# Spreading the per-batch value-projection products over the first attention batch, with new PSUM banks and semaphore waits

A Trainium2 kernel in raw Bass, reviewed for correctness before it was run.

## The reference

~~~python
import numpy as np
import jax
import jax.numpy as jnp
def _softmax(x, axis=-1):
    return jax.nn.softmax(x, axis=axis)
def _gelu(x):
    return jax.nn.gelu(x, approximate=True)
def _silu(x):
    return jax.nn.silu(x)
def _sigmoid(x):
    return jax.nn.sigmoid(x)
def _layernorm(x, axis=-1, eps=1e-05):
    m = jnp.mean(x, axis=axis, keepdims=True)
    v = jnp.var(x, axis=axis, keepdims=True)
    return (x - m) / jnp.sqrt(v + eps)
def _scatter_add(tgt, idx, src, axis=0):
    return tgt.at[idx].add(src)
def _segment_sum(src, seg, n):
    return jax.ops.segment_sum(src, seg, n)
kernel_name = 'mk_flamingo_gated_d1_seqx_r4_84fd6c'
def setup_inputs(seed: int=0):
    np.random.seed(seed)
    _w = jnp.asarray
    def _rec_inputs():
        import jax
        import jax.numpy as jnp
        _rk = jax.random.key(seed)
        x = -0.0003929 + 0.9999 * jax.random.normal(jax.random.fold_in(_rk, 1), (4, 1024, 256), jnp.float32)
        _lenS = 1024 - jax.random.randint(jax.random.fold_in(_rk, 7), (4,), 0, max(1, 1024 // 4) + 1, jnp.int32)
        _lenS2 = 77 - jax.random.randint(jax.random.fold_in(_rk, 8), (4,), 0, max(1, 77 // 4) + 1, jnp.int32)
        _ctx_768P = jax.random.normal(jax.random.fold_in(_rk, 11), (4, 16, 192), jnp.float32)
        _ctx_768c = jax.random.dirichlet(jax.random.fold_in(_rk, 511), 0.3 * jnp.ones((16,), jnp.float32), (4, 77))
        _ctx_768t = jnp.einsum('bsk,bkd->bsd', _ctx_768c, _ctx_768P)
        _ctx_768t = _ctx_768t * jax.lax.rsqrt(jnp.mean(jnp.square(_ctx_768t)) + 1e-12) * 0.953939
        ctx_768 = -7.36909e-05 + 0.999899 * (_ctx_768t + 0.3 * jax.random.normal(jax.random.fold_in(_rk, 611), (4, 77, 192), jnp.float32))
        _g = jax.random.normal(jax.random.fold_in(_rk, 9001), (2, 1), jnp.float32)
        _g = jnp.sign(_g) * jnp.maximum(jnp.abs(_g), 1.0) + (_g == 0) * 1.0
        g_xattn = _g[0]
        g_ffn = _g[1]
        return (x, ctx_768, g_xattn, g_ffn)
    x, ctx_768, g_xattn, g_ffn = _rec_inputs()
    def _L0_xattn_setup():
        import jax, jax.numpy as jnp
        import numpy as np
        EPS = 1e-05
        def layernorm(x, g, b):
            mu = jnp.mean(x, axis=-1, keepdims=True)
            var = jnp.mean(jnp.square(x - mu), axis=-1, keepdims=True)
            return (x - mu) * jax.lax.rsqrt(var + EPS) * g + b
        key = jax.random.key(seed)
        ks = jax.random.split(key, 12)
        B, L1, L2 = (8, 512, 512)
        D1, D2, E = (256, 192, 256)
        s1, s2, se = (D1 ** (-0.5), D2 ** (-0.5), E ** (-0.5))
        return {'modality1': jax.random.normal(ks[0], (B, L1, D1), jnp.float32), 'modality2': jax.random.normal(ks[1], (B, L2, D2), jnp.float32), 'ln1_g': jnp.ones((D1,), jnp.float32), 'ln1_b': jnp.zeros((D1,), jnp.float32), 'ln2_g': jnp.ones((D2,), jnp.float32), 'ln2_b': jnp.zeros((D2,), jnp.float32), 'Wq': jax.random.normal(ks[2], (D1, E), jnp.float32) * s1, 'bq': jax.random.normal(ks[3], (E,), jnp.float32) * 0.01, 'Wk': jax.random.normal(ks[4], (D2, E), jnp.float32) * s2, 'bk': jax.random.normal(ks[5], (E,), jnp.float32) * 0.01, 'Wv': jax.random.normal(ks[6], (D2, E), jnp.float32) * s2, 'bv': jax.random.normal(ks[7], (E,), jnp.float32) * 0.01, 'Wo': jax.random.normal(ks[8], (E, D1), jnp.float32) * se, 'bo': jax.random.normal(ks[9], (D1,), jnp.float32) * 0.01}
    _L0_xattn_all = _L0_xattn_setup()
    _L0_xattn_in = {k: v for k, v in _L0_xattn_all.items() if k in ('ln1_g', 'ln1_b', 'ln2_g', 'ln2_b', 'Wq', 'bq', 'Wk', 'bk', 'Wv', 'bv', 'Wo', 'bo')}
    del _L0_xattn_all
    def _L0_ffn_setup():
        import jax, jax.numpy as jnp
        import numpy as np
        B, S, D, H, E = (2, 512, 256, 1024, 8)
        TOP_K = 2
        key = jax.random.key(seed)
        ks = jax.random.split(key, 5)
        scale = 0.02
        return {'x': jax.random.normal(ks[0], (B, S, D), dtype=jnp.float32), 'gate_w': jax.random.normal(ks[1], (D, E), dtype=jnp.float32) * scale, 'gate_b': jnp.zeros((E,), dtype=jnp.float32), 'w1': jax.random.normal(ks[2], (E, D, H), dtype=jnp.float32) * scale, 'b1': jnp.zeros((E, H), dtype=jnp.float32), 'w2': jax.random.normal(ks[3], (E, H, D), dtype=jnp.float32) * scale, 'b2': jnp.zeros((E, D), dtype=jnp.float32)}
    _L0_ffn_all = _L0_ffn_setup()
    _L0_ffn_in = {k: v for k, v in _L0_ffn_all.items() if k in ('gate_w', 'gate_b', 'w1', 'b1', 'w2', 'b2')}
    del _L0_ffn_all
    return {'x': x, 'ctx_768': ctx_768, 'g_xattn': g_xattn, 'g_ffn': g_ffn, 'L0_xattn_ln1_g': _L0_xattn_in['ln1_g'], 'L0_xattn_ln1_b': _L0_xattn_in['ln1_b'], 'L0_xattn_ln2_g': _L0_xattn_in['ln2_g'], 'L0_xattn_ln2_b': _L0_xattn_in['ln2_b'], 'L0_xattn_Wq': _L0_xattn_in['Wq'], 'L0_xattn_bq': _L0_xattn_in['bq'], 'L0_xattn_Wk': _L0_xattn_in['Wk'], 'L0_xattn_bk': _L0_xattn_in['bk'], 'L0_xattn_Wv': _L0_xattn_in['Wv'], 'L0_xattn_bv': _L0_xattn_in['bv'], 'L0_xattn_Wo': _L0_xattn_in['Wo'], 'L0_xattn_bo': _L0_xattn_in['bo'], 'L0_ffn_gate_w': _L0_ffn_in['gate_w'], 'L0_ffn_gate_b': _L0_ffn_in['gate_b'], 'L0_ffn_w1': _L0_ffn_in['w1'], 'L0_ffn_b1': _L0_ffn_in['b1'], 'L0_ffn_w2': _L0_ffn_in['w2'], 'L0_ffn_b2': _L0_ffn_in['b2']}
def reference(x, ctx_768, g_xattn, g_ffn, L0_xattn_ln1_g, L0_xattn_ln1_b, L0_xattn_ln2_g, L0_xattn_ln2_b, L0_xattn_Wq, L0_xattn_bq, L0_xattn_Wk, L0_xattn_bk, L0_xattn_Wv, L0_xattn_bv, L0_xattn_Wo, L0_xattn_bo, L0_ffn_gate_w, L0_ffn_gate_b, L0_ffn_w1, L0_ffn_b1, L0_ffn_w2, L0_ffn_b2):
    import jax
    import jax.numpy as jnp
    def _L0_xattn_ref(modality1, modality2, ln1_g, ln1_b, ln2_g, ln2_b, Wq, bq, Wk, bk, Wv, bv, Wo, bo):
        import jax, jax.numpy as jnp
        import numpy as np
        EPS = 1e-05
        def layernorm(x, g, b):
            mu = jnp.mean(x, axis=-1, keepdims=True)
            var = jnp.mean(jnp.square(x - mu), axis=-1, keepdims=True)
            return (x - mu) * jax.lax.rsqrt(var + EPS) * g + b
        E = Wq.shape[1]
        scaling = E ** (-0.5)
        x1 = layernorm(modality1, ln1_g, ln1_b)
        x2 = layernorm(modality2, ln2_g, ln2_b)
        q = x1 @ Wq + bq
        k = x2 @ Wk + bk
        v = x2 @ Wv + bv
        scores = jnp.einsum('bqe,bke->bqk', q, k) * scaling
        attn = jax.nn.softmax(scores, axis=-1)
        ctx = jnp.einsum('bqk,bke->bqe', attn, v)
        return ctx @ Wo + bo
    def _L0_ffn_ref(x, gate_w, gate_b, w1, b1, w2, b2):
        import jax, jax.numpy as jnp
        import numpy as np
        B, S, D, H, E = (2, 512, 256, 1024, 8)
        TOP_K = 2
        gate_logits = jnp.einsum('bsd,de->bse', x, gate_w) + gate_b
        gate_weights = jax.nn.softmax(gate_logits, axis=-1)
        topk_values, topk_indices = jax.lax.top_k(gate_weights, TOP_K)
        hidden = jax.nn.relu(jnp.einsum('bsd,edh->bseh', x, w1) + b1)
        expert_out = jnp.einsum('bseh,ehd->bsed', hidden, w2) + b2
        sel = jnp.take_along_axis(expert_out, topk_indices[..., None], axis=2)
        return jnp.sum(topk_values[..., None] * sel, axis=2)
    x = x + jnp.tanh(g_xattn[0]) * _L0_xattn_ref(_layernorm(x, axis=-1), ctx_768, L0_xattn_ln1_g, L0_xattn_ln1_b, L0_xattn_ln2_g, L0_xattn_ln2_b, L0_xattn_Wq, L0_xattn_bq, L0_xattn_Wk, L0_xattn_bk, L0_xattn_Wv, L0_xattn_bv, L0_xattn_Wo, L0_xattn_bo)
    x = x + jnp.tanh(g_ffn[0]) * _L0_ffn_ref(_layernorm(x, axis=-1), L0_ffn_gate_w, L0_ffn_gate_b, L0_ffn_w1, L0_ffn_b1, L0_ffn_w2, L0_ffn_b2)
    return x
_drawn_inputs = setup_inputs
def setup_inputs(seed=0):
    import zlib
    import numpy as np
    out = dict(_drawn_inputs(seed))
    spreads = {'L0_xattn_ln1_g': (1.0, 0.2),
     'L0_xattn_ln1_b': (0.0, 0.489),
     'L0_xattn_ln2_g': (1.0, 0.2),
     'L0_xattn_ln2_b': (0.0, 0.1),
     'L0_ffn_gate_b': (0.0, 0.361),
     'L0_ffn_b1': (0.0, 0.789),
     'L0_ffn_b2': (0.0, 0.358)}
    factors = {'L0_xattn_bq': 34.138, 'L0_xattn_bk': 64.0, 'L0_xattn_bv': 8.0, 'L0_xattn_bo': 7.398}
    for name, (base, spread) in spreads.items():
        noise = np.random.default_rng([zlib.crc32(name.encode()), seed]).standard_normal(out[name].shape)
        drawn = base * np.exp(spread * noise) if base else spread * noise
        out[name] = jnp.asarray(drawn.astype(out[name].dtype))
    for name, factor in factors.items():
        out[name] = (out[name] * factor).astype(out[name].dtype)
    return out
~~~

## The kernel before

This version passed the check below.

Parts that the change does not touch are left out, as marked.

~~~python
import concourse.bass as bass
from concourse import mybir
from contextlib import ExitStack
def gated_attention_and_routed_experts(
    nc, x, ctx_768, g_xattn, g_ffn, ln1_g, ln1_b, ln2_g, ln2_b, Wq, bq, Wk, bk, Wv, bv, Wo, bo,
    gate_w, gate_b, w1, b1, w2, b2, out,
):
    F32, F16, I32, U32 = mybir.dt.float32, mybir.dt.float16, mybir.dt.int32, mybir.dt.uint32
    U8 = mybir.dt.uint8
    ALU = mybir.AluOpType
    ACT = mybir.ActivationFunctionType
    AX = mybir.AxisListType
    ds = bass.ds
    P = 128
    B, L, D = x.shape
    _, LC, DC = ctx_768.shape
    E, _, H = w1.shape
    KO = 2
    T = L // P
    NT = B * T
    ND = D // P
    NH = H // P
    NC = B * LC
    DC2 = DC - P
    N = B * L
    S = (KO * N + E * (P - 1)) // P
    FULL = [max(0, -(-(KO * L * (b + 1) - E * (P - 1)) // P)) for b in range(B)]
    GC, TC = D, D + E
    XW = D + E + 1
    EPS = 1e-5
    SCALE = float(Wq.shape[1]) ** -0.5
    EB = 2
    NB = 2
    AT = {2: 1, 3: 17}
    CNT = {1: 0, 2: 14, 3: 30}
    DX, LX = D + E, LC + E
    U = 4
    NHB = NH // 2
    NA = 4 * NH + 2 * NH
    W0 = 16512
    part_bytes = 2 * E * ND * H
    part_at = [W0 + k * part_bytes + (2 * (P - 1) if k < 2 else 0) for k in range(4)]
    assert ND == 2 and N == 4096 and LC <= P and NC <= 512 and S <= P and 2 * ND * H == N
    xs = nc.dram_tensor("xs", (E * N + P, XW), F32, kind="Internal").ap()
    with ExitStack() as ctx:
        def sb(name, shape, dt=F32):
            return ctx.enter_context(nc.sbuf_tensor(name, shape, dt))
        def sem(name):
            return ctx.enter_context(nc.semaphore(name))
        hid = ctx.enter_context(nc.psum_tensor("hid", [P, 2 * H], F32))
        bank = [hid[:, i * 512:(i + 1) * 512] for i in range(4)]
        bank += [ctx.enter_context(nc.psum_tensor(f"bank{i}", [P, 512], F32)) for i in range(4, 8)]
# ... lines 53 to 56 left out
        RAW = ND * H + NH * D
# ... lines 58 to 60 left out
        def carve(n, dt=F32):
            words = n if dt == F32 else n // 2
            a = pool0[:, off[0]:off[0] + words]
            off[0] += words
            return a if dt == F32 else a.bitcast(dt)
        xg = [carve(XW) for _ in range(U)]
        xTh = [carve(2 * ND * P, F16) for _ in range(2)]
# ... lines 68 to 96 left out
        gates_in = sb("gates_in", [P, 2])
        tg = sb("tg", [P, 2])
        ln1c = sb("ln1c", [P, 2 * ND])
        ln1s = sb("ln1s", [P, ND])
# ... lines 101 to 114 left out
        KT = [scr(NC), scr(NC)]
# ... lines 116 to 122 left out
        VT = [sc2[:, 4 * D:4 * D + NC], sc2[:, 4 * D + NC:4 * D + 2 * NC]]
        sc3 = w1h[:, (E - EB) * ND * H:E * ND * H].bitcast(F32)
        Wq_s = sc3[:, 0:ND * D].rearrange("p (c d) -> p c d", c=ND)
        so = ND * D
        Wo_s = sc3[:, so:so + ND * DX].rearrange("p (c d) -> p c d", c=ND)
        so += ND * DX
        ln2r = sc3[:, so:so + 2 * DC].rearrange("p (c d) -> p c d", c=2)
        so += 2 * DC
        bor = sc3[:, so:so + DX]
        so += DX
        b1row = sc3[0:E * NH, so:so + P]
        assert so + P <= EB * ND * H // 2
# ... lines 135 to 146 left out
        KQ = [sb(f"KQ{c}", [P, B, LX]) for c in range(ND)]
        cst = sb("cst", [P, NC])
        VO = sb("VO", [P, B * DX])
        adr = VO[96:97, 0:E * NA].bitcast(I32).rearrange("p (e n) -> p e n", e=E)
        xb = [sb(f"xb{i}", [P, T, DX]) for i in range(2)]
        xext = sb("xext", [P, T, XW])
        pr = [sb(f"pr{i}", [P, LC]) for i in range(4)]
# ... lines 154 to 247 left out
        s_b1k = sem("s_b1k")
        s_tanh = sem("s_tanh")
        s_ln1 = sem("s_ln1")
        s_cst2 = sem("s_cst2")
# ... lines 252 to 263 left out
        s_vt = sem("s_vt")
        s_vtc = sem("s_vtc")
        s_u = sem("s_u")
        s_woT = sem("s_woT")
# ... lines 268 to 270 left out
        s_wog = sem("s_wog")
        s_wogc = sem("s_wogc")
        s_km = sem("s_km")
        s_kmc = sem("s_kmc")
# ... lines 275 to 277 left out
        s_cp = sem("s_cp")
        s_cc = sem("s_cc")
        s_vo = sem("s_vo")
        s_voc = sem("s_voc")
        s_vob = sem("s_vob")
        s_st = sem("s_st")
        s_mv = sem("s_mv")
# ... lines 285 to 344 left out
        g_ix = sem("g_ix")
        g_T = sem("g_T")
        g_xT = sem("g_xT")
        g_mm1 = sem("g_mm1")
        g_tb = sem("g_tb")
        g_hb = sem("g_hb")
        g_hh = sem("g_hh")
        g_hl = sem("g_hl")
        g_mm2 = sem("g_mm2")
        g_y1 = sem("g_y1")
        g_q = sem("g_q")
        g_y2 = sem("g_y2")
        g_out = sem("g_out")
        s_raw = [sem(f"s_raw{k}") for k in range(6)]
        g_xg = [sem(f"g_xg{u}") for u in range(U)]
        def tile_tokens(ap, b):
            return ap[ds(b * L, L), :].rearrange("(p i) d -> p i d", p=P)
        x_rows = x.rearrange("b l d -> (b l) d")
        out_rows = out.rearrange("b l d -> (b l) d")
        w1_v = w1.rearrange("e (c p) h -> p (e c) h", p=P)
        w2_v = w2.rearrange("e (c p) d -> p (e c) d", p=P)
        def turned(b, i):
            return bank[i % 2 if b < NB else 7][:, 0:ND * P]
        def scored(b, i):
            return bank[2 + i % 2 if b < NB else 6][:, 0:LX]
        def prob_T(b, i):
            return bank[4 if b < NB else 6][0:LC, 0:P]
        def attended(b, i):
            return bank[5 + i % 2 if b < NB else 7][:, 0:DX]
        vo_bank = [0, 1, 4, 5]
        placed = bank[7][:, 0:T * E].rearrange("p (t e) -> p t e", t=T)
        counted = bank[7][:, 0:E]
        turned_row = bank[7][0:1, P:2 * P]
        ranked = bank[7][:, 2 * P:2 * P + 2 * E].rearrange("p (j e) -> p j e", j=2)
        turned_x = bank[5][:, 0:ND * P].bitcast(F16)
        summed = bank[4][:, 0:D]
        def hi_turn(e, j):
            if e < E - EB:
                return 2 * e + j + 1
            return 2 * (E - EB) + ((1, 3), (2, 4))[e - (E - EB)][j]
        def tile_at(j):
            return [j] if 0 <= j < T else []
        def attention_steps(s):
            return [(b, s - AT[b]) for b in range(NB, B) if 0 <= s - AT[b] <= 14]
        def round_of(s):
            for b in range(B):
                if s < FULL[b]:
                    return b
            return B
        def slots_of(r):
            return slice(FULL[r - 1] if r else 0, FULL[r] if r < B else S)
        block = ctx.enter_context(nc.Block())
        @block.sync
        def _(sp):
            def row(ap, n):
                return ap.rearrange("(a n) -> a n", a=1).to_broadcast([P, n])
            sp.dma_start(ctx_s[0:LC, :, :], ctx_768.rearrange("b l d -> l b d")).then_inc(s_ctx, 16)
            sp.dma_start(ln2r[:, 0, :], row(ln2_g, DC)).then_inc(s_ctx, 16)
            sp.dma_start(ln2r[:, 1, :], row(ln2_b, DC)).then_inc(s_ctx, 16)
            for j, g in enumerate((g_xattn, g_ffn)):
                sp.dma_start(gates_in[:, j:j + 1], row(g, 1)).then_inc(s_small, 16)
            sp.dma_start(bor[:, 0:D], row(bo, D)).then_inc(s_small, 16)
            sp.dma_start(gbr[:], row(gate_b, E)).then_inc(s_small, 16)
            with nc.allow_non_contiguous_dma(reason="columns of small vectors"):
# ... lines 409 to 434 left out
            sp.dma_start(xs[E * N:E * N + P, :], xext[:, 0, :]).then_inc(s_zst, 16)
            sp.wait_ge(s_voc, B)
            sp.wait_ge(s_cc, 1)
            load_expert(4)
            load_expert(5)
# ... lines 440 to 477 left out
        def _(pool):
# ... lines 479 to 517 left out
            def scatter_rows(b, first, last):
                for n in range(first, last):
# ... lines 520 to 526 left out
                    g.indirect_dma_start(out=xs, out_offset=bass.IndirectOffsetOnAxis(ap=dest[:, n:n + 1], axis=0),
                                         in_=xext[:, i, :], in_offset=None).then_inc(s_scat, 16)
            def pad_rows():
                pool.wait_ge(s_scat, B * KO * T * 16)
# ... lines 531 to 534 left out
            def scatter_pads(n):
# ... lines 536 to 539 left out
                g.indirect_dma_start(out=xs, out_offset=bass.IndirectOffsetOnAxis(ap=pad_i[:, n:n + 1], axis=0),
                                     in_=xext[:, j, :], in_offset=None, bounds_check=E * N - 1,
                                     oob_is_err=False).then_inc(s_pads, 16)
            def root_1(b):
# ... lines 544 to 556 left out
            def token_ids(b):
                if b:
                    pool.wait_ge(s_scat, b * KO * T * 16)
                else:
                    pool.wait_ge(s_zst, 16)
                g.tensor_copy(xext[:, :, TC].bitcast(I32), tok[:, b * T:(b + 1) * T]).then_inc(s_tok, 1)
# ... lines 563 to 592 left out
            def scatter(s):
# ... lines 594 to 598 left out
                g.indirect_dma_start(out=out_rows,
                                     out_offset=bass.IndirectOffsetOnAxis(ap=idx[s % U][:, 0:1], axis=0),
                                     in_=y2[s % 3], in_offset=None, compute_op=ALU.add).then_inc(g_out, 16)
            index(0)
            index(1)
# ... lines 604 to 631 left out
        def _(act):
# ... lines 633 to 644 left out
            act.wait_ge(s_small, 16 * 10)
            a.activation(tg[:], gates_in[:], ACT.Tanh).then_inc(s_tanh, 1)
            a.mul(ln1s[:], ln1c[:, 0:ND], SCALE).then_inc(s_ln1, 1)
            act.wait_ge(s_ln1, 1)
# ... lines 649 to 666 left out
            def hi_part(e, j):
                k = raw_of[e]
                act.wait_ge(s_scl, e // 2 + 1)
                if e >= E - 2 * EB:
                    act.wait_ge(s_lo, (3 if e < E - EB else 5) + j)
                wh, src = ((w1h, raw_1[k]), (w2h, raw_2[k]))[j]
                a.activation(wh[:, ds(e * ND * H, ND * H)], src, ACT.Copy,
# ... lines 674 to 681 left out
            for c in range(ND):
                act.wait_ge(s_vt, c + 1)
                a.activation(VT[c], bank[2 + c][:, 0:NC], ACT.Identity, bias=bvc[:, c:c + 1]).then_inc(s_vtc, 1)
            for c in range(ND):
                act.wait_ge(s_kq, c + 1)
# ... lines 687 to 690 left out
            act.wait_ge(s_cp, 1)
            a.mul(cst[:], bank[6][:, 0:NC], SCALE).then_inc(s_cc, 1)
            square(2, 0)
            def rows_copy(b, i):
# ... lines 695 to 707 left out
            def high_rows(b, first, last):
                act.wait_ge(s_xn, b * T + last)
                if b:
                    act.wait_ge(s_scat, b * KO * T * 16)
                else:
                    act.wait_ge(s_zst, 16)
                a.copy(xe16[:, first:last, 0:D], xb[b % 2][:, first:last, 0:D]).then_inc(s_x16h, last - first)
# ... lines 715 to 844 left out
        def _(dve):
# ... lines 846 to 854 left out
            dve.wait_ge(s_const, 16)
            v.tensor_scalar(rs2[0:LC, :], mv2[0:LC, :, 1], EPS, None, ALU.add).then_inc(s_mv2, 1)
            dve.wait_ge(s_rs2, 1)
            for b in range(B):
# ... lines 859 to 866 left out
            def scales_start(p):
                dve.wait_ge(s_nrm, p + 1)
                if p:
                    dve.wait_ge(s_bnd, 2 * p)
                v.tensor_copy(nrm[:].rearrange("p e k -> p (e k)"), bank[7 if p else 3][:, 0:6]).then_inc(s_nrmc, 1)
            def scales(p):
                e = slice(2 * p, 2 * p + 2)
# ... lines 874 to 877 left out
                dve.wait_ge(s_bnd, 2 * p + 2)
                v.tensor_scalar(sclr[:], bnd[:], 1e-15, None, ALU.max).then_inc(s_bnd2, 1)
                dve.wait_ge(s_bnd2, p + 1)
                v.tensor_scalar(bnd2[:], sclr[:].bitcast(I32), 0x7F800000, None, ALU.bitwise_and).then_inc(s_msb, 1)
                dve.wait_ge(s_msb, p + 1)
                v.reciprocal(sclr[:], bnd2[:].bitcast(F32)).then_inc(s_sclr, 1)
                dve.wait_ge(s_sclr, p + 1)
                v.tensor_scalar(scl[:, e, 0], sclr[:, :, 0], 2.0 ** 14, None, ALU.mult)
                v.tensor_scalar(scl[:, e, 1], sclr[:, :, 1], 2.0 ** 13, None, ALU.mult).then_inc(s_scl, 1)
                dve.wait_ge(s_scl, p + 1)
                v.tensor_tensor(gg[:, e], scl[:, e, 0], scl[:, e, 1], ALU.mult).then_inc(s_gg, 1)
# ... lines 889 to 904 left out
            def lo_parts(e):
                lo_part(e, 0)
                lo_part(e, 1)
            def stats_1(b, first, last):
                if first == 0:
                    dve.wait_ge(s_x[b % 2], (b // 2 + 1) * 16)
                for i in range(first, last):
                    v.bn_stats(st[b % 2][:, i, :], xb[b % 2][:, i, 0:D]).then_inc(s_st, 1)
            def mean_1(b):
                dve.wait_ge(s_st, (b + 1) * T)
                v.memset(tick[:], 0)
                for i in range(T):
                    v.bn_aggr(mv[b % 2][:, i, :], st[b % 2][:, i, :]).then_inc(s_mv, 1)
                dve.wait_ge(s_mv, (b + 1) * T)
                v.tensor_scalar(vv[b % 2][:], mv[b % 2][:, :, 1], 1.0 + EPS, EPS * EPS, ALU.mult, ALU.add).then_inc(s_vv, 1)
            stats_1(0, 0, T)
            mean_1(0)
            dve.wait_ge(s_small, 16 * 10)
            dve.wait_ge(s_u, 1)
            v.tensor_tensor(uq[:], bank[7][:, 0:ND], bqc[:], ALU.add).then_inc(s_uc, 1)
            v.scalar_tensor_tensor(gw_s[:], bank[7][:, 8:8 + E].rearrange("p (a e) -> p a e", a=1).to_broadcast([P, ND, E]),
                                   -1.0 / D, gw_s[:], ALU.mult, ALU.add).then_inc(s_gwc, 1)
            dve.wait_ge(s_gwc, 1)
            for c in range(ND):
                v.tensor_copy(KQ[c][:, :, LC:LX], gw_s[:, c:c + 1, :].to_broadcast([P, B, E])).then_inc(s_gkq, 1)
            dve.wait_ge(s_b1c, 1)
            v.tensor_copy(b1s[:], b1raw[:]).then_inc(s_b1k, 1)
            dve.wait_ge(s_wog, 1)
            v.tensor_copy(Wo_s[:, :, D:DX], bank[7][:, 32:32 + ND * E].rearrange("p (c e) -> p c e", c=ND)).then_inc(s_wogc, 1)
            v.tensor_copy(bor[:, D:DX], bank[7][:, 64:64 + E]).then_inc(s_wogc, 1)
            dve.wait_ge(s_km, 1)
            for c in range(ND):
                v.scalar_tensor_tensor(KQ[c][:, :, 0:LC], bank[7][:, 0:NC].rearrange("p (b n) -> p b n", b=B), -1.0 / D,
                                       KQ[c][:, :, 0:LC], ALU.mult, ALU.add).then_inc(s_kmc, 1)
            scales_start(0)
            dve.wait_ge(s_tanh, 1)
            dve.wait_ge(s_wogc, 2)
            for b in range(B):
                dve.wait_ge(s_vo, b + 1)
                v.tensor_tensor(VO[0:LC, b * DX:(b + 1) * DX], bank[vo_bank[b]][0:LC, 0:DX], bor[0:LC, :], ALU.add).then_inc(s_voc, 1)
            dve.wait_ge(s_voc, B)
            v.tensor_scalar(VO[0:LC, :], VO[0:LC, :], tg[0:LC, 0:1], None, ALU.mult).then_inc(s_vob, 1)
            scales(0)
            stats_1(1, 0, T)
            mean_1(1)
            seg_n = [0]
            def seg_step(ins):
                seg_n[0] += 1
                ins.then_inc(s_seg, 1)
            def seg_wait():
                dve.wait_ge(s_seg, seg_n[0])
            def segments_1(old, new):
                seg_step(v.tensor_tensor(seg_d[:], new[:], old[:], ALU.subtract))
                seg_wait()
                seg_step(v.tensor_tensor(seg_c[:], incl[:], seg_d[:].rearrange("p (a e) -> p a e", a=1).to_broadcast([P, E, E]),
                                         ALU.mult))
                seg_wait()
                seg_step(v.tensor_reduce(seg_e[:], seg_c[:], AX.X, ALU.add))
                seg_wait()
                seg_step(v.scalar_tensor_tensor(seg_b[:], seg_e[:], total[:, 0:1], seg_d[:], ALU.add, ALU.subtract))
                seg_wait()
                seg_step(v.tensor_tensor(seg_u[:], old[:], seg_b[:], ALU.subtract))
                seg_step(v.tensor_tensor(total[:], total[:], seg_e[:, E - 1:E], ALU.add))
            def segments_2():
                seg_wait()
                seg_step(v.scalar_tensor_tensor(seg_r[:, 1:E + 1], seg_u[:], float(P), rows_e[:], ALU.mult, ALU.add))
                seg_wait()
                seg_step(v.tensor_tensor(seg_s[:], seg_r[:, 1:E + 1], seg_r[:, 0:E], ALU.subtract))
                seg_wait()
                seg_step(v.scalar_tensor_tensor(seg_t[:], seg_b[:], slot[:, 0:1], seg_s[:], ALU.is_le, ALU.mult))
                seg_step(v.tensor_copy(seg_r[:, 0:1], seg_r[:, E:E + 1]))
                seg_wait()
                seg_step(v.tensor_reduce(seg_x[:], seg_t[:], AX.X, ALU.add))
                seg_wait()
                seg_step(v.tensor_tensor(slot_off[:], slot_off[:], seg_x[:], ALU.add))
                seg_wait()
            def counts_1(r):
# ... lines 982 to 984 left out
                seg_wait()
                seg_step(v.tensor_scalar(ntj[:], nti[:], P.bit_length() - 1, None, ALU.arith_shift_right))
                seg_wait()
                seg_step(v.tensor_copy(seg_f[r % 2][:], ntj[:]))
# ... lines 989 to 995 left out
            def partials_1():
                r = B
                dve.wait_ge(s_rowT, r)
                seg_step(v.tensor_scalar(nti[:], nti[:], P - 1, None, ALU.add))
                seg_wait()
                seg_step(v.tensor_scalar(ntj[:], nti[:], P.bit_length() - 1, None, ALU.arith_shift_right))
                seg_wait()
                seg_step(v.tensor_copy(seg_f[r % 2][:], ntj[:]))
                seg_wait()
                segments_1(seg_f[(r + 1) % 2], seg_f[r % 2])
            def partials_2():
# ... lines 1007 to 1014 left out
                seg_wait()
                v.tensor_scalar(slot_row[:], slot_row[:], float(E * N), None, ALU.min).then_inc(s_row, 1)
            def tables(r):
                at = slots_of(r)
                dve.wait_ge(s_rowT, r + 1)
                v.tensor_copy(row_tab[:, at], turned_row[:, at]).then_inc(s_tab, 1)
                dve.wait_ge(s_tab, 3 * r + 1)
                v.tensor_scalar(exp_tab[:, at], row_tab[:, at], N.bit_length() - 1, None,
                                ALU.arith_shift_right).then_inc(s_rtab, 1)
                dve.wait_ge(s_rtab, 2 * r + 1)
                v.tensor_scalar(exp_tab[:, at], exp_tab[:, at], E - 1, None, ALU.min).then_inc(s_rtab, 1)
                dve.wait_ge(s_rtab, 2 * r + 2)
                v.tensor_scalar(at_tab[:, at], exp_tab[:, at], NA, None, ALU.mult).then_inc(s_tab, 2)
            def pads():
                full, ceil = seg_f[(B - 1) % 2], seg_f[B % 2]
# ... lines 1030 to 1035 left out
                def per_e(ap):
                    return ap[:].rearrange("p (a e) -> p a e", a=1).to_broadcast([P, 2, E])
                step(v.tensor_scalar(pad_full[:], full[:], float(P), None, ALU.mult))
                step(v.tensor_scalar(pad_ceil[:], ceil[:], float(P), None, ALU.mult))
                done()
                step(v.tensor_tensor(pad_c[:], pos_last[:], per_e(pad_full), ALU.is_ge))
# ... lines 1042 to 1047 left out
            def pads_place():
# ... lines 1049 to 1063 left out
                step(v.tensor_tensor(pad_o[:], pad_o[:], pad_c[:], ALU.mult))
                step(v.tensor_scalar(pad_a[:], pad_a[:], -float(2 * E * N), None, ALU.add))
                done()
                step(v.tensor_tensor(pad_a[:], pad_a[:], pad_o[:], ALU.mult))
                done()
                v.tensor_scalar(pad_i[:].rearrange("p (j e) -> p j e", j=2), pad_a[:], float(2 * E * N), None,
                                ALU.add).then_inc(s_padi, 1)
            def score_in(b, i):
                dve.wait_ge(s_sc, b * T + i + 1)
                if i == 0:
                    dve.wait_ge(s_rs, b + 1)
                    dve.wait_ge(s_cc, 1)
                if b * T + i >= 4:
                    dve.wait_ge(s_p2, b * T + i - 3)
                o = scored(b, i)
                v.scalar_tensor_tensor(pr[i % 4][:], o[:, 0:LC], rs[b % 2][:, i:i + 1], cst[:, ds(b * LC, LC)], ALU.mult, ALU.add)
                v.tensor_copy(xb[b % 2][:, i, D:DX], o[:, LC:LX]).then_inc(s_si, 1)
                dve.wait_ge(s_si, b * T + i + 1)
                v.tensor_reduce(nms[:, i:i + 1], pr[i % 4][:], AX.X, ALU.max, negate=True).then_inc(s_nm, 1)
# ... lines 1083 to 1099 left out
            def mean_2(b):
# ... lines 1101 to 1104 left out
                dve.wait_ge(s_mv3, (b + 1) * T)
                v.tensor_scalar(vv[b % 2][:], mv[b % 2][:, :, 1], EPS, None, ALU.add).then_inc(s_vv3, 1)
            def rows_norm_2(b, first, last):
                dve.wait_ge(s_rs3, b + 1)
# ... lines 1109 to 1117 left out
            def choose_1(b):
                dve.wait_ge(s_rs3, b + 1)
                v.tensor_tensor(lgd[:], xb[b % 2][:, :, D:DX], rs[b % 2][:].rearrange("p (t a) -> p t a", a=1).to_broadcast([P, T, E]),
                                ALU.mult).then_inc(s_lga, 1)
                dve.wait_ge(s_lga, b + 1)
# ... lines 1123 to 1145 left out
            def gates(b):
# ... lines 1147 to 1151 left out
                dve.wait_ge(s_gr, b + 1)
                v.tensor_scalar(gr[:], gr[:], tg[:, 1:2], None, ALU.mult).then_inc(s_gtg, 1)
                dve.wait_ge(s_gtg, b + 1)
                dve.wait_ge(s_ge, b + 1)
                if b:
                    dve.wait_ge(s_scat, b * KO * T * 16)
                else:
                    dve.wait_ge(s_zst, 16)
                v.tensor_tensor(xext[:, :, GC:TC], ge[:], gr[:].rearrange("p (t a) -> p t a", a=1).to_broadcast([P, T, E]),
                                ALU.mult).then_inc(s_gx, 1)
            def places(b):
                dve.wait_ge(s_pos, b + 1)
                for k in range(KO):
                    v.tensor_tensor(ohp[:, k * T:(k + 1) * T, :], oh[:, k, :, :], placed, ALU.mult).then_inc(s_ohp, 1)
                if b == B - 1:
                    v.tensor_copy(pos_last[:], placed[:, T - 2:T, :]).then_inc(s_posl, 1)
                dve.wait_ge(s_ohp, 2 * (b + 1))
                v.tensor_reduce(lp[:], ohp[:], AX.X, ALU.add).then_inc(s_lp, 1)
                v.tensor_reduce(msum[:], msk[:].rearrange("p t e -> p e t"), AX.X, ALU.add).then_inc(s_msum, 1)
                dve.wait_ge(s_lp, b + 1)
                if b:
                    dve.wait_ge(s_scat, b * KO * T * 16)
                v.scalar_tensor_tensor(dest[:], ixf[:].rearrange("p k t -> p (k t)"), float(N), lp[:], ALU.mult,
                                       ALU.add).then_inc(s_dest, 1)
                dve.wait_ge(s_msum, b + 1)
                v.tensor_tensor(macc[:], macc[:], msum[:], ALU.add).then_inc(s_macc, 1)
            def tile_of(b, k):
                for i in tile_at(k - 4):
                    row_sums(b, i, i + 1)
                    residual(b, i)
                for i in tile_at(k - 5):
                    stats_2(b, i, i + 1)
                for i in tile_at(k - 1):
                    score_in(b, i)
            for k in range(T + 5):
                tile_of(0, k)
                if k in (1, 2):
                    lo_part(0, k - 1)
                if k in (3, 5):
                    lo_part(1, k // 2 - 1)
                if k == 9:
                    scales_start(1)
                if k == 10:
                    scales(1)
            mean_2(0)
            lo_part(2, 0)
            choose_1(0)
            choose_2(0)
            gates(0)
            places(0)
            rows_norm_2(0, T // 2, T)
            lo_part(3, 0)
            lo_part(3, 1)
            for k in range(T + 5):
                tile_of(1, k)
                if k == 1:
                    scales_start(2)
                    low_rows(0, 0, T)
                    scales(2)
                if k in (2, 3):
                    lo_part(4, k - 2)
                if k == 4:
                    counts_1(0)
                if k in (5, 6):
                    lo_part(5, k - 5)
                if k == 6:
                    counts_2()
                if k == 8:
                    tables(0)
                if k == 9:
# ... lines 1222 to 1254 left out
            def attention_end(s):
                for b, j in attention_steps(s):
                    if j in (0, 1):
                        stats_1(b, j * T // 2, (j + 1) * T // 2)
                    if j == 1:
                        mean_1(b)
                    if j == 11:
                        choose_1(b)
# ... lines 1263 to 1332 left out
        def _(pe):
# ... lines 1334 to 1381 left out
            def norms(p):
                pe.wait_ge(s_ssq, 2 * p + 2)
                if p:
                    pe.wait_ge(s_nrmc, p)
                else:
                    pe.wait_ge(s_vtc, ND)
                t.matmul(bank[7 if p else 3][:, 0:6], ones[:], ssq[:, 2 * p:2 * p + 2, :].rearrange("p e k -> p (e k)"),
                         start=True, stop=True).then_inc(s_nrm, 1)
            pe.wait_ge(s_gwc, 1)
            pe.wait_ge(s_uc, 1)
            for kc in range(ND):
                for c in range(ND):
                    t.matmul(bank[7][:, 32 + kc * E:32 + (kc + 1) * E], WoT[:, c, kc * P:(kc + 1) * P], gw_s[:, c, :],
                             start=c == 0, stop=c == ND - 1)
            for c in range(ND):
                mm = t.matmul(bank[7][:, 64:64 + E], boc[:, c:c + 1].to_broadcast([P, P]), gw_s[:, c, :],
                              start=c == 0, stop=c == ND - 1)
            mm.then_inc(s_wog, 1)
            pe.wait_ge(s_uc, 1)
            pe.wait_ge(s_b1c, 1)
            for ec in range(ND):
                mm = t.matmul(bank[6][:, 0:NC], uq[:, ec:ec + 1].to_broadcast([P, P]), KT[ec], start=ec == 0, stop=ec == ND - 1)
            mm.then_inc(s_cp, 1)
            pe.wait_ge(s_wogc, 2)
            pe.wait_ge(s_kqc, ND)
            for c in range(ND):
                mm = t.matmul(bank[7][:, 0:NC].rearrange("p (b n) -> p b n", b=B), ones[:], KQ[c][:, :, 0:LC],
                              start=c == 0, stop=c == ND - 1)
            mm.then_inc(s_km, 1)
            norms(0)
            pe.wait_ge(s_vtc, ND)
            for b in range(B):
                for ec in range(ND):
                    mm = t.matmul(bank[vo_bank[b]][0:LC, 0:DX], VT[ec][:, b * LC:(b + 1) * LC], Wo_s[:, ec, :],
                                  start=ec == 0, stop=ec == ND - 1)
                mm.then_inc(s_vo, 1)
            pe.wait_ge(s_cc, 1)
            pe.wait_ge(s_voc, B)
            pe.wait_ge(s_kmc, ND)
            pe.wait_ge(s_nrmc, 1)
            def count(r):
                pe.wait_ge(s_macc, r + 1)
                pe.wait_ge(s_nrmc, 4 if r else 3)
                if r:
                    pe.wait_ge(s_tab, 3 * r)
                t.matmul(counted, ones16[:], macc[:], start=True, stop=True).then_inc(s_cnt, 1)
            def turn_table(r):
                pe.wait_ge(s_row, r + 1)
                t.matmul(turned_row, slot_row[:, 0:1], ident[:], start=True, stop=True).then_inc(s_rowT, 1)
            def rank_pads():
                pe.wait_ge(s_padc, 1)
                o = ranked
                t.matmul(o, before16[:], pad_c16[:], start=True, stop=False)
                t.matmul(o[:, 1:2, :], ones16[:], pad_c16[:, 0:1, :], start=False, stop=True).then_inc(s_rank, 1)
            def turn(b, i):
                pe.wait_ge(s_x[b % 2], (b // 2 + 1) * 16)
                if b < NB:
                    if b * T + i >= 2:
                        pe.wait_ge(s_xT, b * T + i - 1)
                    if (b, i) == (1, 0):
                        pe.wait_ge(s_restc, 4)
                elif i == 0:
                    pe.wait_ge(s_nrmc, 4)
                    pe.wait_ge(s_ohp, 2 * b)
                    pe.wait_ge(s_tab, 3 * b - 2)
                else:
                    pe.wait_ge(s_x1, b * T + i - 1)
                for c in range(ND):
                    mm = t.transpose(turned(b, i)[:, c * P:(c + 1) * P], xb[b % 2][:, i, c * P:(c + 1) * P], ident[:])
                mm.then_inc(s_t1, 1)
            def scores(b, i):
                pe.wait_ge(s_xT, b * T + i + 1)
                if b < NB:
                    if b * T + i >= 2:
                        pe.wait_ge(s_si, b * T + i - 1)
                elif b * T + i > NB * T:
                    pe.wait_ge(s_prT, b * T + i)
                else:
                    pe.wait_ge(s_x1, b * T)
                o = scored(b, i)
                for c in range(ND):
                    mm = t.matmul(o, xT[i % 2][:, c, :], KQ[c][:, b, :], start=c == 0, stop=c == ND - 1)
                mm.then_inc(s_sc, 1)
            def turn_prob(b, i):
                pe.wait_ge(s_pr, b * T + i + 1)
                if b < NB and b * T + i:
                    pe.wait_ge(s_prT, b * T + i)
                t.transpose(prob_T(b, i), pr[i % 4][:], ident[:]).then_inc(s_p2, 1)
            def attend(b, i):
                pe.wait_ge(s_prT, b * T + i + 1)
                if b < NB:
                    if b * T + i >= 2:
                        pe.wait_ge(s_x1, b * T + i - 1)
                    else:
                        pe.wait_ge(s_vob, 1)
                else:
                    pe.wait_ge(s_xT, b * T + min(i + 2, T))
                t.matmul(attended(b, i), prT[i % 2][0:LC, :], VO[0:LC, ds(b * DX, DX)], start=True,
                         stop=True).then_inc(s_o, 1)
            def lo_raw(b):
                e = by_pe[b]
                pe.wait_ge(s_xT, (b + 1) * T)
                pe.wait_ge(s_si, (b + 1) * T)
                pe.wait_ge(s_diag, 2 * b + 2)
                for j in range(4):
                    t.matmul(bank[j], diag, raw_2[raw_of[e]][:, j * 512:(j + 1) * 512], start=True, stop=False)
            def lo_rest(b):
                e = by_pe[b]
                pe.wait_ge(s_hi1, hi_turn(e, 1))
                for j in range(4):
                    t.matmul(bank[j], minus16, w2h[:, ds(e * NH * D + j * 512, 512)], start=False,
                             stop=True).then_inc(s_rest, 1)
            def position(b):
                pe.wait_ge(s_m16, b + 1)
                pe.wait_ge(s_x1, (b + 1) * T)
                pe.wait_ge(s_nrmc, (2, 4, 4, 4)[b])
                if b:
                    pe.wait_ge(s_macc, b)
                    pe.wait_ge(s_tab, 3 * b - 2)
                t.matmul(placed, before16[:], msk16[:], start=True, stop=False)
                for j in range(1, T):
                    t.matmul(placed[:, j:T, :], ones16[:], msk16[:, 0:T - j, :], start=False, stop=False)
                t.matmul(placed, ones16[:], macc[:].rearrange("p (a e) -> p a e", a=1).to_broadcast([P, T, E]),
                         start=False, stop=True).then_inc(s_pos, 1)
            def tile_of(b, k):
                for i in tile_at(k):
                    turn(b, i)
                for i in tile_at(k - 1):
                    scores(b, i)
                for i in tile_at(k - 2):
                    turn_prob(b, i)
                for i in tile_at(k - 3):
                    attend(b, i)
            for k in range(T + 3):
                tile_of(0, k)
                if k == 8:
                    norms(1)
            lo_raw(0)
            lo_rest(0)
            position(0)
            for k in range(T + 3):
                tile_of(1, k)
                if k == 0:
                    pe.wait_ge(s_ohp, 2)
                    norms(2)
                if k == 2:
                    count(0)
                if k == 6:
                    turn_table(0)
                if k == 8:
                    pe.wait_ge(s_tab, 1)
                    norms(3)
            lo_raw(1)
            lo_rest(1)
            def attention_mid(s):
                for b, j in attention_steps(s):
                    for i in tile_at(j - 3):
                        turn_prob(b, i)
                    for i in tile_at(j - 2):
                        turn(b, i)
            def attention_end(s):
                for b, j in attention_steps(s):
                    for i in tile_at(j - 2):
                        scores(b, i)
                    for i in tile_at(j - 3):
                        attend(b, i)
# ... lines 1548 to 1571 left out
            def part(k, s, n):
                lo = part_at[k]
                size = 2 * P if k < 2 else 2 * D
                val = pe.snap(adr_of[s, n], donate=True, min_val=lo, max_val=lo + part_bytes - size,
                              guaranteed_mod_val=lo % size, out_of_modulus=size)
# ... lines 1577 to 1588 left out
            def hidden(s):
                pe.wait_ge(g_xT, s + 1)
                xt = xTh[s % 2]
                for c in range(NH):
# ... lines 1593 to 1599 left out
                    for dc in range(ND):
                        wh, wl = (part(k, s, (c * ND + dc) * 2 + k) for k in range(2))
                        xhl, xh = xt[:, 2 * dc * P:2 * (dc + 1) * P], xt[:, 2 * dc * P:(2 * dc + 1) * P]
                        if dc == 0:
                            t.matmul(o, wh, xhl, start=True, stop=False)
                            t.matmul(o[:, 0:P], wl, xh, start=False, stop=False)
                        else:
                            t.matmul(o[:, 0:P], wl, xh, start=False, stop=False)
                            mm = t.matmul(o, wh, xhl, start=False, stop=True)
# ... lines 1609 to 1642 left out
            for s in range(S):
# ... lines 1644 to 1647 left out
                if s + 1 < S:
                    hidden(s + 1)
                else:
                    load_adr(s, 4 * NH)
                attention_mid(s)
                output(s)
                attention_end(s)
_INS = ['x', 'ctx_768', 'g_xattn', 'g_ffn', 'L0_xattn_ln1_g', 'L0_xattn_ln1_b', 'L0_xattn_ln2_g', 'L0_xattn_ln2_b',
        'L0_xattn_Wq', 'L0_xattn_bq', 'L0_xattn_Wk', 'L0_xattn_bk', 'L0_xattn_Wv', 'L0_xattn_bv', 'L0_xattn_Wo',
        'L0_xattn_bo', 'L0_ffn_gate_w', 'L0_ffn_gate_b', 'L0_ffn_w1', 'L0_ffn_b1', 'L0_ffn_w2', 'L0_ffn_b2']
_OUTS = [((4, 1024, 256), 'float32')]
def kernel(**inputs):
# ... lines 1660 to 1665 left out
    for name in _INS:
        a = _np.ascontiguousarray(inputs[name])
        arrays[f"in_{name}_dram"] = a
        args.append(nc.dram_tensor(f"in_{name}_dram", a.shape, _mybir.dt.from_np(a.dtype), kind="ExternalInput").ap())
    for i, (shape, dtype) in enumerate(_OUTS):
        dt = _mybir.dt.from_np(_np.dtype(dtype))
        args.append(nc.dram_tensor(f"out_{i}_dram", shape, dt, kind="ExternalOutput").ap())
# ... lines 1673 to 1677 left out
~~~

## The change

The products of V with the output projection for all four batches used to run as one block before attention began, and PE and DVE both waited for all of them. This version computes only batch 0 up front, in bank 5, and places batches 1 to 3 between the tile steps of batch 0, in banks 6 and 7, which are idle at those steps. The tanh gate is applied to the bias row once, so that each batch needs a single fused multiply-add out of PSUM. The layer-norm statistics of batch 1 move into the later steps of the same loop.

~~~diff
--- before.py
+++ after.py
@@ -370,9 +370,9 @@
         def prob_T(b, i):
             return bank[4 if b < NB else 6][0:LC, 0:P]
         def attended(b, i):
             return bank[5 + i % 2 if b < NB else 7][:, 0:DX]
-        vo_bank = [0, 1, 4, 5]
+        vo_bank = [5, 6, 7, 7]
         placed = bank[7][:, 0:T * E].rearrange("p (t e) -> p t e", t=T)
         counted = bank[7][:, 0:E]
         turned_row = bank[7][0:1, P:2 * P]
         ranked = bank[7][:, 2 * P:2 * P + 2 * E].rearrange("p (j e) -> p j e", j=2)
@@ -931,23 +931,23 @@
             v.tensor_copy(b1s[:], b1raw[:]).then_inc(s_b1k, 1)
             dve.wait_ge(s_wog, 1)
             v.tensor_copy(Wo_s[:, :, D:DX], bank[7][:, 32:32 + ND * E].rearrange("p (c e) -> p c e", c=ND)).then_inc(s_wogc, 1)
             v.tensor_copy(bor[:, D:DX], bank[7][:, 64:64 + E]).then_inc(s_wogc, 1)
+            dve.wait_ge(s_tanh, 1)
+            dve.wait_ge(s_wogc, 2)
+            v.tensor_scalar(bor[0:LC, :], bor[0:LC, :], tg[0:LC, 0:1], None, ALU.mult).then_inc(s_vob, 1)
             dve.wait_ge(s_km, 1)
             for c in range(ND):
                 v.scalar_tensor_tensor(KQ[c][:, :, 0:LC], bank[7][:, 0:NC].rearrange("p (b n) -> p b n", b=B), -1.0 / D,
                                        KQ[c][:, :, 0:LC], ALU.mult, ALU.add).then_inc(s_kmc, 1)
             scales_start(0)
-            dve.wait_ge(s_tanh, 1)
-            dve.wait_ge(s_wogc, 2)
-            for b in range(B):
+            def values(b):
+                dve.wait_ge(s_vob, 1)
                 dve.wait_ge(s_vo, b + 1)
-                v.tensor_tensor(VO[0:LC, b * DX:(b + 1) * DX], bank[vo_bank[b]][0:LC, 0:DX], bor[0:LC, :], ALU.add).then_inc(s_voc, 1)
-            dve.wait_ge(s_voc, B)
-            v.tensor_scalar(VO[0:LC, :], VO[0:LC, :], tg[0:LC, 0:1], None, ALU.mult).then_inc(s_vob, 1)
+                v.scalar_tensor_tensor(VO[0:LC, b * DX:(b + 1) * DX], bank[vo_bank[b]][0:LC, 0:DX], tg[0:LC, 0:1], bor[0:LC, :],
+                                       ALU.mult, ALU.add).then_inc(s_voc, 1)
+            values(0)
             scales(0)
-            stats_1(1, 0, T)
-            mean_1(1)
             seg_n = [0]
             def seg_step(ins):
                 seg_n[0] += 1
                 ins.then_inc(s_seg, 1)
@@ -1188,8 +1188,14 @@
                 if k in (1, 2):
                     lo_part(0, k - 1)
                 if k in (3, 5):
                     lo_part(1, k // 2 - 1)
+                if k in (3, 4, 6):
+                    values((k + 1) // 2 if k < 6 else 3)
+                if k in (7, 8):
+                    stats_1(1, (k - 7) * T // 2, (k - 6) * T // 2)
+                if k == 8:
+                    mean_1(1)
                 if k == 9:
                     scales_start(1)
                 if k == 10:
                     scales(1)
@@ -1408,16 +1414,20 @@
                 mm = t.matmul(bank[7][:, 0:NC].rearrange("p (b n) -> p b n", b=B), ones[:], KQ[c][:, :, 0:LC],
                               start=c == 0, stop=c == ND - 1)
             mm.then_inc(s_km, 1)
             norms(0)
-            pe.wait_ge(s_vtc, ND)
-            for b in range(B):
+            def values(b):
+                if b == 0:
+                    pe.wait_ge(s_vtc, ND)
+                if b == 1:
+                    pe.wait_ge(s_cc, 1)
+                if b == B - 1:
+                    pe.wait_ge(s_voc, b)
                 for ec in range(ND):
                     mm = t.matmul(bank[vo_bank[b]][0:LC, 0:DX], VT[ec][:, b * LC:(b + 1) * LC], Wo_s[:, ec, :],
                                   start=ec == 0, stop=ec == ND - 1)
                 mm.then_inc(s_vo, 1)
-            pe.wait_ge(s_cc, 1)
-            pe.wait_ge(s_voc, B)
+            values(0)
             pe.wait_ge(s_kmc, ND)
             pe.wait_ge(s_nrmc, 1)
             def count(r):
                 pe.wait_ge(s_macc, r + 1)
@@ -1472,9 +1482,9 @@
                 if b < NB:
                     if b * T + i >= 2:
                         pe.wait_ge(s_x1, b * T + i - 1)
                     else:
-                        pe.wait_ge(s_vob, 1)
+                        pe.wait_ge(s_voc, i + 1)
                 else:
                     pe.wait_ge(s_xT, b * T + min(i + 2, T))
                 t.matmul(attended(b, i), prT[i % 2][0:LC, :], VO[0:LC, ds(b * DX, DX)], start=True,
                          stop=True).then_inc(s_o, 1)
@@ -1513,9 +1523,12 @@
                 for i in tile_at(k - 3):
                     attend(b, i)
             for k in range(T + 3):
                 tile_of(0, k)
+                if k in (2, 3, 5):
+                    values((k + 1) // 2)
                 if k == 8:
+                    pe.wait_ge(s_voc, B)
                     norms(1)
             lo_raw(0)
             lo_rest(0)
             position(0)
~~~

## The check

The check is the build for the chip, then a run in the instruction-level simulator with its race detector on. The run must end, and the outputs must be finite and agree with the reference within bounds. The ways it can end:

A. it passes
B. a data race: two accesses to the same memory (SBUF, PSUM or DRAM) that nothing orders, a PSUM bank conflict among them
C. a semaphore race: a wait that different increments can meet, or an increment or clear that is not ordered with a wait and can change what the wait sees
D. deadlock or hang: instructions wait on each other for ever, whether the build finds the cycle, the simulator stops, or the run times out
E. NaN or inf turns up in an output or on the way
F. wrong values: finite, but they differ from the reference by more than the check allows
G. a read of memory that was never written or still holds another tile's data, or an access out of bounds
H. the build refuses the kernel: no space, an operand or instruction that the hardware rules do not allow, or a check of the builder such as low-precision accumulation
I. the chip stops the program with an error

## The review, before the run

**DVE batch indices (least trusted).** PE and DVE must each handle batches 0, 1, 2 and 3 once.

- PE runs `values(0)`, then `if k in (2, 3, 5): values((k + 1) // 2)`. This gives 3//2 = 1, 4//2 = 2 and 6//2 = 3, which is correct.
- DVE runs `values(0)`, then `if k in (3, 4, 6): values((k + 1) // 2 if k < 6 else 3)`. At k = 3 this is 4//2 = 2. At k = 4 it is 5//2 = 2. At k = 6 it is 3.

DVE therefore handles 0, 2, 2, 3. Batch 1 is never evacuated from bank 6, and batch 2 is evacuated twice. The expression fits PE's steps, but DVE's steps are one later.

**Why no semaphore stops it.** `s_voc` counts instructions, not batches, so it still reaches 4.
- `attend(0, 1)` waits `s_voc` ≥ 2, which the first `values(2)` supplies. It then overwrites bank 6, whose batch 1 product nobody has read.
- PE `values(3)` waits `s_voc` ≥ 3, which the second `values(2)` supplies. Bank 7 is therefore not overwritten during that read.
- `norms(1)` waits `s_voc` ≥ B, which the fourth increment supplies.

The kernel runs on without a hang or a visible race.

**Consequence.** `VO[0:LC, DX:2*DX]` is columns 264 to 527 of partitions 0 to 76. The visible code has no other writer for it: `adr` lies on partition 96 only, and `VO` is its own `sb` allocation. The old in-place `tensor_scalar` over all of `VO[0:LC, :]` is gone. `attend(1, 0)` reads `VO[0:LC, ds(b * DX, DX)]` with b = 1. The simulator holds NaN there, so the matmul delivers NaN into bank 5, and `residual(1, 0)` carries it into batch 1's rows. Batch 0 stays correct. The root is a never-written read; it most likely shows as NaN on the way.

**Banks otherwise.**
- Bank 5: `values(0)` follows the same visible PE waits as the old batch 3 product in that bank. `attend(0, 0)` waits `s_voc` ≥ 1, after DVE's read. Safe.
- Bank 6: PE waits `s_cc` before `values(1)`, so ACT has read `cst`'s source. Safe.
- Bank 7: PE waits `s_kmc` ≥ ND before the loop. `norms(1)` follows all four evacuations. Safe.
- Banks 0, 1 and 4 lose their value products. The old code wrote them after the same preceding waits, so `turn` and `prob_T` may use them.

**DVE same-engine order.** The gated `bor` write follows `s_wogc` ≥ 2 and `s_tanh`, and `values` waits `s_vob`. The repeated write of batch 2's block follows `score_in(0, 3)`'s wait on `s_si`, which comes from a later instruction than the first write.

**Progress.** DVE at k = 3 needs `s_vo` = 3, which PE gives after its own k = 3. That PE step needs score work DVE has already done. PE at k = 5 needs `s_voc` = 3 and `s_x1` = 1, both from DVE at k = 4. DVE's `values(3)` at k = 6 needs only that PE step. No cycle is visible. SP's `s_voc` ≥ B gate before experts 4 and 5 is now met later. A hidden ACT wait on those experts inside early batch 0 would be the remaining hang risk. `norms(2)` comes only in batch 1, which makes that unlikely.

**Scratch reuse.** `scales(0)` now precedes most value products, so the conversions of experts 0 and 1 may overlap them. `sc3`, which holds `Wo_s` and `bor`, lies in the last two experts of `w1h`. SP's `load_expert(4)` writes there only after `s_voc` ≥ B, and the conversions of the last two experts need `scales(3)`, after DVE's batch 0 loop. Safe.

**Numerics and legality.** tg·(VWo) + tg·bor equals the former tg·(VWo + bor) up to rounding. The fused instruction has one PSUM tensor input and a `[P, 1]` SBUF scalar, which is allowed. Moving `stats_1(1)` and `mean_1(1)` to k = 7 and 8 keeps their order and counts.

Chances: A 3, B 4, C 2, D 5, E 47, F 4, G 33, H 1, I 1.

Forecast: E.

## The result

The version read memory that it had not written, or went out of bounds.

~~~text
RuntimeError: Attempt to read data for sbuf tensor VO (id: 54) accessed memory that's uninitialized
~~~

## The repair

A later version passed the same check. Against the failing version:

~~~diff
--- before.py
+++ after.py
@@ -1184,19 +1184,19 @@
                 for i in tile_at(k - 1):
                     score_in(b, i)
             for k in range(T + 5):
                 tile_of(0, k)
                 if k in (1, 2):
                     lo_part(0, k - 1)
                 if k in (3, 5):
                     lo_part(1, k // 2 - 1)
                 if k in (3, 4, 6):
-                    values((k + 1) // 2 if k < 6 else 3)
+                    values(k // 2)
                 if k in (7, 8):
                     stats_1(1, (k - 7) * T // 2, (k - 6) * T // 2)
                 if k == 8:
                     mean_1(1)
                 if k == 9:
                     scales_start(1)
                 if k == 10:
                     scales(1)
             mean_2(0)
~~~

## Why

**The fault.** The change splits one loop over batches into calls at chosen steps of the batch 0 loop, separately on PE and on DVE. Each side computes the batch number from its own step `k`.

PE calls `values(0)` before the loop and then has:

`if k in (2, 3, 5):` / `values((k + 1) // 2)`

This gives 3 // 2 = 1, 4 // 2 = 2 and 6 // 2 = 3. PE produces batches 0, 1, 2, 3.

DVE calls `values(0)` and then has:

`if k in (3, 4, 6):` / `values((k + 1) // 2 if k < 6 else 3)`

At k = 3 this is 4 // 2 = 2, at k = 4 it is 5 // 2 = 2, and at k = 6 it is 3. DVE evacuates batches 0, 2, 2, 3. PE's formula was used at steps that come one later on DVE, so batch 1 drops out and batch 2 is written twice.

**From there to the message.** DVE's `values(b)` writes `VO[0:LC, b * DX:(b + 1) * DX]`. With `DX = D + E` = 264, batch 1's block is columns 264 to 527 of partitions 0 to 76. No other printed line writes it. The version before the change filled all four blocks in `for b in range(B):`.

The waits do not notice. `s_voc` rises by one per evacuation whichever batch it is, so it still reaches 4.

- `attend(0, 1)` waits for 2, gets it from the first `values(2)`, and overwrites bank 6, where batch 1's unread product lies.
- PE's `values(3)` waits for 3 and gets it from the second `values(2)`.
- `pe.wait_ge(s_voc, B)` before `norms(1)` is met by `values(3)`.

PE then goes on to batch 1. In its second loop, k = 3 reaches `attend(1, 0)`, which reads `VO[0:LC, ds(b * DX, DX)]` with b = 1. Those are the bytes that were never written, and the simulator stops with "sbuf tensor VO (id: 54) accessed memory that's uninitialized". It stops at the read, before a product with the fill value can reach bank 5.

**The repair.** It changes one line, to `values(k // 2)`. Now 3 // 2 = 1, 4 // 2 = 2 and 6 // 2 = 3, so DVE evacuates 0, 1, 2, 3 and every block of `VO` is written.

The counts also regain their meaning. `s_voc` ≥ 2 now says that bank 6 has been read before `attend(0, 1)` reuses it. `s_voc` ≥ 3 says that bank 7 has been read before PE's `values(3)` writes it. This cures the fault and does not merely silence the check: batch 1's product now reaches the matmul that uses it.

The rest of the change stayed as it was in the version that passed: `vo_bank = [5, 6, 7, 7]`, the gated `bor`, the fused instruction, the later `stats_1` and `mean_1`, and the new waits. None of these lines caused the failure.

**What is not settled.** The message names the tensor, not the instruction, columns or trip. That the reader is `attend(1, 0)` follows from the printed code: batch 0's block was written. The int32 view `adr` on partition 96 shares the tensor, but a repair that does not touch it passed. What the outputs would have been without the uninitialised-read check was not run.

## On a chip

Yes, by the code: batch 1's attention would multiply by whatever bytes lay in that block of `VO`, with no wait to stop it, so batch 1's rows, and the expert routing computed from them, would be wrong unless those bytes happened to hold the right values. What those bytes would be is shown by nothing here, and no chip run is shown.

## The review in hindsight

The review found the cause: it tabulated both index expressions, got 0, 1, 2, 3 against 0, 2, 2, 3, and saw that `s_voc` counts evacuations rather than batches. It also named the reading instruction, `attend(1, 0)`, and the columns. It then chose E, while the run ended as G.

The step that went wrong is "The simulator holds NaN there, so the matmul delivers NaN into bank 5". It took for granted that the read is allowed and that only its product is noticed. The review itself wrote "The root is a never-written read" and then forecast the later symptom.

The order of events in the code, taken with ending G of the check, pointed to G. `attend(1, 0)` must read `VO` before anything can be written to bank 5, and the block has no writer at all. The first thing a check can object to is therefore the read. The question was how the version fails first, so G was the better choice, and the 47 against 33 split put the two the wrong way round.

## What to carry to other kernels

When a loop over batches is split into calls at chosen steps on two engines, write out the index each side computes at each of its steps, and compare the two lists. A formula moved to steps that are one later can give other numbers. A semaphore that counts completions shows how many pieces are done, not which, so a skipped piece and a repeated one can cancel in the count. When a block of an SBUF tensor that `matmul` reads has no writer, expect the simulator to stop at the read itself, before any NaN is carried further.
